# A change to a kernel

A Trainium2 kernel in raw Bass. Each change is traced through the code before it is run; then its result is given, and at the end why.

## The inputs

From the reference program:

~~~python
kernel_name = 'mk_vit_tower_d1_tok_img256_r4_bb9d0c'
~~~

The reference program's inputs, by name, type and shape:

~~~text
x: float32 [32, 64, 75, 3]
L0_tok_A: float32 [75, 75]
L0_tok_W0: float32 [3, 128]
L0_tok_b0: float32 [128]
L0_tok_g0: float32 [128]
L0_tok_be0: float32 [128]
L0_tok_m0: float32 [128]
L0_tok_v0: float32 [128]
L0_tok_W1: float32 [128, 128]
L0_tok_b1: float32 [128]
L0_tok_g1: float32 [128]
L0_tok_be1: float32 [128]
L0_tok_m1: float32 [128]
L0_tok_v1: float32 [128]
L0_tok_W2: float32 [128, 64]
L0_tok_b2: float32 [64]
L0_tok_g2: float32 [64]
L0_tok_be2: float32 [64]
L0_tok_m2: float32 [64]
L0_tok_v2: float32 [64]
L0_attn_ln1_w: float32 [64]
L0_attn_ln1_b: float32 [64]
L0_attn_in_proj_w: float32 [128, 64]
L0_attn_conv_w: float32 [64, 1, 3]
L0_attn_conv_b: float32 [64]
L0_attn_ssm_B: float32 [64, 8]
L0_attn_ssm_C: float32 [64, 8]
L0_attn_ssm_D: float32 [64]
L0_attn_out_proj_w: float32 [64, 64]
L0_attn_ln2_w: float32 [64]
L0_attn_ln2_b: float32 [64]
L0_attn_fc1_w: float32 [256, 64]
L0_attn_fc1_b: float32 [256]
L0_attn_fc2_w: float32 [64, 256]
L0_attn_fc2_b: float32 [64]
L0_ffn_ln1_w: float32 [64]
L0_ffn_ln2_w: float32 [64]
L0_ffn_wq: float32 [64, 64]
L0_ffn_wk: float32 [32, 64]
L0_ffn_wv: float32 [32, 64]
L0_ffn_wo: float32 [64, 64]
L0_ffn_router_w: float32 [8, 64]
L0_ffn_w1: float32 [8, 170, 64]
L0_ffn_w2: float32 [8, 64, 170]
L0_ffn_w3: float32 [8, 170, 64]
~~~

## The kernel

This version passes the check below. Parts that the changes do not touch are left out, as marked.

~~~python
from contextlib import ExitStack
import numpy as np
import concourse.bass as bass
from concourse import mybir
F32 = mybir.dt.float32
F32R = mybir.dt.float32r
BF16 = mybir.dt.bfloat16
ALU = mybir.AluOpType
ACT = mybir.ActivationFunctionType
AX = mybir.AxisListType
P = 128
SEQS, T, V, CIN, C1, C = 32, 64, 75, 3, 128, 64
FRAMES = SEQS * T
TILES = FRAMES // P
PAIRS = TILES // 2
SF = 12
NSTEP = -(-FRAMES // SF)
SUMS = NSTEP * SF
STEPS = 8
GF = STEPS * SF
GTILES = -(-NSTEP // STEPS)
LOOP = 5
REST = NSTEP - LOOP * STEPS
HALF = SF // 2 * V
# ... lines 25 to 28 left out
XR = len(PRODUCTS) * CIN + 3
LOADS = 16 * 3
FFB = 4
NH, HD, NKV, NE = 4, 16, 2, 8
HID = int(8 / 3 * C)
NHID = NE * HID
NHB = -(-NHID // P)
MASKED = -1e30
GT = 4
VW = HD + 1
CHUNK = 2
# ... lines 40 to 53 stand in the diff
def lane_tiles(g):
# ... lines 55 to 72 stand in the diff
        out[name] = (at, n)
        at += n
# ... lines 75 to 77 left out
FIRST = "a"
# ... lines 79 to 86 left out
    first, last = b * P, min((b + 1) * P, NHID) - 1
    return last - first + 1, first // HID, last // HID - first // HID + 1
GCN_AT, GCN_N = offsets(GCN_PARTS)
TAIL_AT, TAIL_N = offsets(TAIL_PARTS)
MOE_AT, MOE_N = offsets(MOE_PARTS)
def program(nc, x, gcn, tail, moe, out):
    ctx = ExitStack()
    with ctx:
        def sb(name, shape, dt=F32):
            return ctx.enter_context(nc.sbuf_tensor(name, shape, dt))
        def sem(name):
            return ctx.enter_context(nc.semaphore(name))
        gcn_sb = sb("gcn_sb", [P, GCN_N])
        tail_sb = sb("tail_sb", [P, TAIL_N])
        moe_sb = sb("moe_sb", [P, MOE_N])
        def g(name, rows=P):
            at, n = GCN_AT[name]
            return gcn_sb[0:rows, at:at + n]
        def w(name, r0=0, r1=P):
            at, n = TAIL_AT[name]
            return tail_sb[r0:r1, at:at + n]
        def m(name, rows=P):
            at, n = MOE_AT[name]
            return moe_sb[0:rows, at:at + n]
# ... lines 111 to 116 stand in the diff
        buf_g = sb("buf_g", [P, GF * V // 2])
# ... lines 118 to 123 left out
        at = 2 * BLOCKS * C1
        h1 = buf_1[0:BR, 0:at].rearrange("v (b k c) -> v b k c", b=2, c=C1)
        h2, h2w = (buf_1[:, at + n * 4 * HALF:at + (n + 1) * 4 * HALF].rearrange("p (b n) -> p b n", b=2)
# ... lines 127 to 131 left out
        mean_a = sb("mean_a", [P, V])
# ... lines 133 to 135 left out
        c2 = sb("c2", [P, 2, C])
        c2_b = sb("c2_b", [P, C])
        w2s = sb("w2s", [P, 2, C])
        w2m = sb("w2m", [P, 2])
        bn_e = sb("bn_e", [P, C1 + 1 + C])
        bn_t = sb("bn_t", [P, 2, C1 + 1 + C])
        h_tok = sb("h_tok", [P, TILES, C])
# ... lines 143 to 145 left out
        n_tok = sb("n_tok", [P, TILES, C])
        d_tok = sb("d_tok", [P, TILES, C])
# ... lines 148 to 153 stand in the diff
        n_ch = sb("n_ch", [P, LANES, GC])
        xc_pad = sb("xc_pad", [P, LANES, 2 * GT, T + 2])
        xc_tok = sb("xc_tok", [P, LANES, GP, P])
        bc = sb("bc", [P, 8])
        bcs = sb("bcs", [P, 1])
# ... lines 159 to 170 left out
        at = n_s + 5 * n_l
# ... lines 172 to 183 left out
        hh = buf_g[:, 0:NHB * CT].rearrange("p (b n) -> p b n", b=NHB)
        act_h = buf_g[:, NHB * CT:(NHB + 2) * CT].rearrange("p (b n) -> p b n", b=2)
        eo = buf_1[:, 0:CHUNK * NE * C].rearrange("p (t n) -> p t n", t=CHUNK)
# ... lines 187 to 194 stand in the diff
        mean_summed, mean_ready = sem("mean_summed"), sem("mean_ready")
        inverse_ready, guess_ready = sem("inverse_ready"), sem("guess_ready")
        w0_ready, w1g_high, w1g_low, bn1_ready, w2_ready = (
            sem("w0_ready"), sem("w1g_high"), sem("w1g_low"), sem("bn1_ready"), sem("w2_ready"))
        g_high = sem("g_high")
# ... lines 200 to 203 left out
        h2_free, h2w_free = sem("h2_free"), sem("h2w_free")
        pad_zero, vb_zero, vb_ones = sem("pad_zero"), sem("vb_zero"), sem("vb_ones")
        wh_ready, wl_ready = sem("wh_ready"), sem("wl_ready")
        def lanes(name):
            return [sem(f"{name}_{n}") for n in range(LANES)]
        h_summed, norm_ready, norm_turned, norm_ch = (
            lanes("h_summed"), lanes("norm_ready"), lanes("norm_turned"), lanes("norm_ch"))
        xz_summed, xc_copied, conv_ready, xc_silu, z_silu = (
            lanes("xz_summed"), lanes("xc_copied"), lanes("conv_ready"), lanes("xc_silu"), lanes("z_silu"))
        xc_turned, xc_tok_ready, cum_summed, yz_ready, mix_summed, h_new_ready = (
            lanes("xc_turned"), lanes("xc_tok_ready"), lanes("cum_summed"), lanes("yz_ready"),
            lanes("mix_summed"), lanes("h_new_ready"))
        fc1_summed, gelu_ready, fc2_summed = lanes("fc1_summed"), lanes("gelu_ready"), lanes("fc2_summed")
        qk_summed, qk_ready, kf_summed, kb_ready, v_summed, v_ready = (
            lanes("qk_summed"), lanes("qk_ready"), lanes("kf_summed"), lanes("kb_ready"), lanes("v_summed"),
            lanes("v_ready"))
        s_summed, s_masked, s_shifted, exp_ready, pt_turned, pt_ready = (
            lanes("s_summed"), lanes("s_masked"), lanes("s_shifted"), lanes("exp_ready"), lanes("pt_turned"),
            lanes("pt_ready"))
        pv_summed, y_ready, y_turned, y_ch, wo_summed, x4_ready = (
            lanes("pv_summed"), lanes("y_ready"), lanes("y_turned"), lanes("y_ch"), lanes("wo_summed"),
# ... lines 225 to 231 stand in the diff
            sem("eo_summed"), sem("eo_gated"), sem("out_ready"), sem("stored"))
        pool_chain = sem("pool_chain")
        dve_chain = sem("dve_chain")
# ... lines 235 to 237 left out
        gx_ps = ps[0:GF, 7, 0:CIN * V]
        def split(ap, a):
            return ap.rearrange("p (a b) -> p a b", a=a)
# ... lines 241 to 243 left out
        def _(sp):
# ... lines 245 to 277 left out
            for c in range(CHUNKS):
                tiles = slice(CHUNK * c, CHUNK * (c + 1))
                sp.wait_ge(out_ready, c + 1)
                sp.dma_start(out.rearrange("(j p) c -> p j c", p=P)[:, tiles, :],
                             y_tok[:, tiles, :]).then_inc(stored, 16)
            sp.wait_ge(stored, 16 * CHUNKS)
        @block.tensor
# ... lines 285 to 290 stand in the diff
                mm.then_inc(gx_summed, 1)
# ... lines 292 to 334 left out
            def tile(i, steps):
                at = i * STEPS
                for s in range(steps or STEPS):
# ... lines 338 to 348 left out
                        pe.wait_ge(g_ready, 2 * (at + s + 1))
# ... lines 350 to 360 stand in the diff
                    mm = pe.transpose(ps[:, bank_of(g), p * P:(p + 1) * P], src[:, j:j + 2, :], ident)
                mm.then_inc(done, 1)
            def last_layer(g):
                pe.wait_ge(h2w_free, 2 + steps_for(g))
# ... lines 365 to 374 stand in the diff
                                   w2s[:].rearrange("p a c -> p (a c)"), start=True, stop=True)
# ... lines 376 to 379 left out
            def mixer_in(g):
# ... lines 381 to 467 left out
            def values(g):
                pe.wait_ge(pt_ready[g % LANES], 2 * (g // LANES) + 2)
                for k in range(GP):
                    for par in range(2):
                        for q in range(2):
                            for kv in range(NKV):
                                at = (((k * 2 + q) * 2 + par) * NKV + kv) * 2 * VW
                                o = ((k * 2 + par) * NKV + kv) * 2 * VW
                                b = k * NKV + kv
                                mm = pe.matmul(ps[q * T:(q + 1) * T, bank_of(g), o:o + 2 * VW],
                                               sm[:, g % LANES, par, b * P + q * T:b * P + (q + 1) * T],
                                               vb[:, g % LANES, at:at + 2 * VW], start=True, stop=True)
                mm.then_inc(pv_summed[g % LANES], 1)
# ... lines 481 to 489 left out
            def turn_tokens(g):
# ... lines 491 to 495 left out
            def router(g):
                pe.wait_ge(f_ready[g % LANES], g // LANES + 1)
                for k in range(GT):
                    j = g * GT + k
# ... lines 500 to 553 stand in the diff
                rows = block_of_hidden(b)[0]
                if c % 2 == 0 and b == 0:
                    g = c * CHUNK // GT
                    pe.wait_ge(f_ready[g % LANES], g // LANES + 1)
                for bank, hi, lo, done, free in ((0, w1_h, w1_l, e1_summed, silu_ready),
# ... lines 559 to 562 left out
                    part = slice(b * P, b * P + rows)
                    tokens = f_r[:, c * CT:(c + 1) * CT]
                    pe.matmul(o, hi[:, part], tokens, start=True, stop=False)
                    pe.matmul(o, lo[:, part], tokens, start=False, stop=True).then_inc(done, 1)
            def down(k):
                c, b = divmod(k, NHB)
                rows, e, ne = block_of_hidden(b)
# ... lines 570 to 583 stand in the diff
                    mm.then_inc(eo_summed, 1)
            with pe.Fori(0, LOOP) as i:
# ... lines 586 to 588 left out
            done = 0
            for j in range(MOE_BLOCKS + LAG):
                if j < MOE_BLOCKS:
# ... lines 592 to 605 stand in the diff
                    act.wait_ge(g_summed, 2 * k + v + 1)
                    act.activation(gh[:, par, v * HALF:(v + 1) * HALF], g_ps[:, v, :], ACT.Copy).then_inc(g_high, 1)
# ... lines 608 to 617 left out
            def rsqrt_guess(t):
                guesses[0] += 1
                act.wait_ge(inverse_ready, guesses[0])
                act.activation(t, t, ACT.Sqrt).then_inc(guess_ready, 1)
# ... lines 622 to 642 left out
            def norm_scale(n, g, scale, bias=None):
                act.wait_ge(norm_turned[g % LANES], 3 * (g // LANES) + n + 1)
                if bias is None:
                    act.activation(n_ch[:, g % LANES, :], ps[:, bank_of(g), 0:GC], ACT.Copy,
                                   scale=scale).then_inc(norm_ch[g % LANES], 1)
# ... lines 648 to 655 stand in the diff
                               ps[:, bank_of(g), 0:GC].rearrange("p (q t) -> p q t", t=T),
                               ACT.Copy).then_inc(xc_copied[g % LANES], 1)
            def silu_z(g):
                act.activation(z_ch[:, g % LANES, :], ps[:, bank_of(g), GC:2 * GC],
                               ACT.Silu).then_inc(z_silu[g % LANES], 1)
# ... lines 661 to 697 left out
            def tokens_high(g):
                act.wait_ge(f_turned[g % LANES], g // LANES + 1)
                act.activation(f_r[:, g * GT * P:(g + 1) * GT * P], ps[:, bank_of(g), :], ACT.Copy,
                               scale=w("rms2_w")).then_inc(f_high[g % LANES], 1)
# ... lines 702 to 755 stand in the diff
                    if s == 0:
                        act.wait_ge(moe_loaded, 16)
# ... lines 758 to 765 stand in the diff
            def silu(k):
                rows = block_of_hidden(k % NHB)[0]
                act.wait_ge(e1_summed, k + 1)
                if k >= 2:
                    act.wait_ge(hh_ready, k - 1)
# ... lines 771 to 826 stand in the diff
                pool.wait_ge(resid_ready, c * CHUNK // GT + 1)
                n = NE * C // 2
                while n >= C:
# ... lines 830 to 839 stand in the diff
            def link(ins):
                chain[0] += 1
                ins.then_inc(dve_chain, 1)
                dve.wait_ge(dve_chain, chain[0])
            def bcast(ap, n):
                return ap.rearrange("p (a o) -> p a o", o=1).to_broadcast([ap.shape[0], ap.shape[1], n])
# ... lines 846 to 852 stand in the diff
                dve.tensor_tensor(part[2], gx_rest[:], part[1], ALU.subtract).then_inc(gx_part2, 1)
            dve.wait_ge(gcn_loaded, 16)
            bn0, bn1, bn2 = g("bn0", XR), g("bn1"), g("bn2")
# ... lines 856 to 859 left out
            def rsqrt(e, t, invert=True):
                guesses[0] += 1
                if invert:
                    dve.reciprocal(t[:, 0, :], e).then_inc(inverse_ready, 1)
                dve.wait_ge(guess_ready, guesses[0])
                link(dve.tensor_tensor(t[:, 1, :], t[:, 0, :], t[:, 0, :], ALU.mult))
                link(dve.scalar_tensor_tensor(out=t[:, 1, :], in0=t[:, 1, :], scalar=-0.5, in1=e,
                                              op0=ALU.mult, op1=ALU.mult))
                link(dve.scalar_tensor_tensor(out=t[:, 1, :], in0=t[:, 1, :], scalar=1.5, in1=t[:, 0, :],
                                              op0=ALU.add, op1=ALU.mult))
# ... lines 870 to 873 left out
            def bn_shift(s, c, bn, n):
                link(dve.tensor_tensor(s, s, bn[:, 0:n], ALU.mult))
                link(dve.tensor_tensor(c, bn[:, 2 * n:3 * n], bn[:, 3 * n:4 * n], ALU.subtract))
                link(dve.tensor_tensor(c, c, s, ALU.mult))
                return dve.tensor_tensor(c, c, bn[:, 4 * n:5 * n], ALU.add)
# ... lines 879 to 939 left out
            def tiles(t, g):
                return t[:, tiles_of(g), :]
            def tile_cols(t, g):
                return tiles(t, g).rearrange("p j c -> p (j c)")
            def row(ap):
# ... lines 945 to 963 stand in the diff
                mean = row_a[:, tiles_of(g)]
# ... lines 965 to 967 left out
            def both_tokens(g):
                return ps[:, bank_of(g), :].rearrange("p (j a c) -> p j a c", a=2, c=C)
            def h_tokens(g):
# ... lines 971 to 979 stand in the diff
            cw = w("conv_w")
            def convolve(g):
# ... lines 982 to 992 left out
            def gate_y(g):
# ... lines 994 to 998 left out
                dve.tensor_tensor(cw_ch[:, g % LANES, :], cv, z_ch[:, g % LANES, :],
                                  ALU.mult).then_inc(yz_ready[g % LANES], 1)
            def add_mixer(g):
                dve.wait_ge(mix_summed[g % LANES], g // LANES + 1)
# ... lines 1003 to 1008 stand in the diff
                dve.tensor_tensor(tile_cols(h_new, g), tile_cols(h_tok, g), ps[:, bank_of(g), 0:GC],
                                  ALU.add).then_inc(h_new_ready[g % LANES], 1)
                dve.wait_ge(h_new_ready[g % LANES], g // LANES + 1)
# ... lines 1012 to 1039 left out
            def add_attention(g):
                dve.wait_ge(wo_summed[g % LANES], g // LANES + 1)
                dve.tensor_tensor(tile_cols(x_new, g), tile_cols(x_tok, g), ps[:, bank_of(g), 0:GC],
                                  ALU.add).then_inc(x4_ready[g % LANES], 1)
# ... lines 1044 to 1050 stand in the diff
                                  .to_broadcast([P, GT, 2, C]), ALU.mult).then_inc(norm_ready[g % LANES], 1)
            def tokens_low(g):
                cols = slice(g * GT * P, (g + 1) * GT * P)
# ... lines 1054 to 1089 left out
            def router_gates(g):
# ... lines 1091 to 1095 left out
                link(dve.tensor_tensor(b, b, e, ALU.mult))
                o1, o2 = own(oh1, g), own(oh2, g)
# ... lines 1098 to 1188 stand in the diff
            def hidden(k):
                b = k % NHB
                rows = block_of_hidden(b)[0]
# ... lines 1192 to 1195 left out
            def weigh(c, t):
                j = c * CHUNK + t
                if t == 0:
                    dve.wait_ge(eo_summed, c + 1)
# ... lines 1200 to 1206 stand in the diff
                if j < MOE_BLOCKS:
                    hidden(j)
                c, left = divmod(j - LAG, NHB)
                if left == NHB - 1 and c >= 0:
# ... lines 1211 to 1218 stand in the diff
    tok = lambda n: f["L0_tok_" + n]
    at = lambda n: f["L0_attn_" + n]
# ... lines 1221 to 1290 left out
    w2 = np.zeros((P, NHB, 2, C), np.float32)
    for b in range(NHB):
        rows, e, _ = block_of_hidden(b)
# ... lines 1294 to 1311 left out
~~~

## The check

Each version is built for the chip and then run in the instruction-level simulator with its race detector on. The run must end, and the outputs must be finite and agree with the reference within bounds. A version can fail by a data race, a semaphore race, a deadlock, NaN or inf, wrong values, a read of memory that it has not written, or a refusal by the build. The simulator fills memory that was never written with NaN and refuses most reads of bytes that still belong to an earlier tile.

## Change 1, to the kernel above

~~~diff
--- before.py
+++ after.py
@@ -40,14 +40,13 @@
 CT = CHUNK * P
 WARM_START = 4
 NG = TILES // GT
-BASES = (5, 60, 115)
 GP = GT // 2
 GC = GP * P
 PIECES = 4
+PARTS = 3
 CHUNKS = TILES // CHUNK
 MOE_BLOCKS = CHUNKS * NHB
 LAG = 3
-LAST_UNIT = 59
 LANES = 2
 def tiles_of(g):
     return slice(g * GT, (g + 1) * GT)
@@ -55,18 +54,48 @@
     return slice(g % LANES * GT, (g % LANES + 1) * GT)
 def steps_for(g):
     return -(-(g + 1) * GT * P // SF)
-def units_beside(s):
-    return [(g, s - base) for g, base in enumerate(BASES) if 0 <= s - base <= LAST_UNIT]
-def units_in_tail(k):
-    first = REST - BASES[2]
-    out = [(2, first + k)] if 0 <= k <= LAST_UNIT - first else []
-    return out + [(3, u) for u in range(LAST_UNIT + 1) if 3 + u * 9 // 8 == k]
+PLACES = dict(
+    last_layer=0, h_tokens=1, rsqrt_0=1, h_residual=2, normalise_0=3, turn_0=4, scale_0=5, mixer_in=5, x_norm_0=5,
+    copy_xc=6, convolve=6, silu=7, turn_xc=8, skip=8, copy_tok=9, running_sums=9, gate_y=10, mixer_out=11,
+    add_mixer=12, square_1=13, rsqrt_1=13, add_x=14, normalise_1=15, turn_1=16, scale_1=17, fc1_a=17, gelu_a=18,
+    fc1_b=19, gelu_b=20, fc2=21, add_mlp=22, square_2=23, rsqrt_2=23, normalise_2=25, turn_2=26, x_norm_2=26,
+    scale_2=27, qk_0=27, rotate_0=28, qk_1=29, rotate_1=30, fold=31, keys_a=32, keys_b=33, make_values=34,
+    copy_values=35, scores_0=36, mask_0=37, shift_0=38, scores_1=38, exp_0=39, mask_1=39, shift_1=40, probs_0=40,
+    copy_p0=41, exp_1=41, probs_1=42, copy_p1=43, values=44, divide=45, turn_y=46, copy_y=47, project=47,
+    add_attention=48, rsqrt_3=48, residual=49, scale_twice=50, turn_tokens=51, tokens_high=52, tokens_low=53,
+    router=54, logits=55, router_exp=56, softmax=57, first=58, second=59, gates=60)
+WRITES_BANK = ("last_layer", "turn_0", "mixer_in", "turn_xc", "running_sums", "mixer_out", "turn_1", "fc1_a", "fc1_b",
+               "fc2", "turn_2", "qk_0", "qk_1", "fold", "make_values", "scores_0", "scores_1", "probs_0", "probs_1",
+               "values", "turn_y", "project", "turn_tokens", "router")
+def places_from(base):
+    return {name: base + at for name, at in PLACES.items()}
+def places_beside_gx(base):
+    out, late = {}, 0
+    for at in range(max(PLACES.values()) + 1):
+        here = [name for name, a in PLACES.items() if a == at]
+        for name in here:
+            if name not in WRITES_BANK:
+                out[name] = base + at + late
+        for name in here:
+            if name in WRITES_BANK:
+                while (base + at + late) % STEPS in (STEPS - 1, 0):
+                    late += 1
+                out[name] = base + at + late
+    return out
+WHEN = (places_from(5), places_beside_gx(49), places_from(90), places_from(REST + 4))
+def last_write(g, s):
+    before = [name for name in WRITES_BANK if WHEN[g][name] <= s]
+    return before[-1] if before else None
 def bank_of(g):
-    return 7 if g == NG - 1 else 6
+    return 6 + g % LANES
 def down_lag(k):
     return LAG + 1 if k % NHB == 0 else LAG
-def chunk_bank(c):
-    return 6 if c == CHUNKS - 2 else 4
+RING = (6, 4, 5)
+def tile_bank(n):
+    return 4 + n % 2 if n < 4 else RING[(n - 4) % 3]
+def tile_in_bank(n):
+    before = [k for k in range(n) if tile_bank(k) == tile_bank(n)]
+    return before[-1] if before else None
 def offsets(parts):
     at, out = 0, {}
     for name, n in parts:
@@ -111,6 +140,7 @@
         x_tile = sb("x_tile", [V, CIN * GF])
         gx_parts = sb("gx_parts", [GF, 3, CIN, V], BF16)
         gx_rest = sb("gx_rest", [GF, CIN * V])
+        gx_full = sb("gx_full", [GF, CIN * V])
         gx_rows = nc.dram_tensor("gx_rows", (3, CIN, GF, V), BF16).ap()
         buf_ch = sb("buf_ch", [P, LANES, 2 * GP * 2 * NH * T])
         buf_ff = sb("buf_ff", [P, LANES, FFB, GC])
@@ -148,6 +178,7 @@
         y_tok = sb("y_tok", [P, TILES, C])
         q_tok = y_tok
         row_a = sb("row_a", [P, TILES])
+        exponent = sb("exponent", [P, 2, TILES])
         row_s = sb("row_s", [P, TILES])
         row_v = sb("row_v", [P, 2, TILES])
         row_t = sb("row_t", [P, 2, 2, TILES])
@@ -187,8 +218,8 @@
         ps = ctx.enter_context(nc.psum_tensor("ps", [P, 8, 512], F32))
         gcn_loaded, tail_loaded, moe_loaded = sem("gcn_loaded"), sem("tail_loaded"), sem("moe_loaded")
         gcn_rest_loaded, x_loaded = sem("gcn_rest_loaded"), sem("x_loaded")
-        gx_summed, gx_part0, gx_left, gx_part1, gx_part2 = (
-            sem("gx_summed"), sem("gx_part0"), sem("gx_left"), sem("gx_part1"), sem("gx_part2"))
+        gx_summed, gx_copied, gx_part0, gx_left, gx_part1, gx_part2 = (
+            sem("gx_summed"), sem("gx_copied"), sem("gx_part0"), sem("gx_left"), sem("gx_part1"), sem("gx_part2"))
         ones_ready, rows_stored = sem("ones_ready"), sem("rows_stored")
         pad_rows = sem("pad_rows")
         rows_loaded = [sem("rows_loaded_a"), sem("rows_loaded_b")]
@@ -225,7 +256,7 @@
             lanes("x4_ready"))
         f_turned, f_high, lg_summed, lg_ready, lexp_ready = (
             lanes("f_turned"), lanes("f_high"), lanes("lg_summed"), lanes("lg_ready"), lanes("lexp_ready"))
-        f_ready = lanes("f_ready")
+        f_ready, h_read, squared, scaled = lanes("f_ready"), lanes("h_read"), lanes("squared"), lanes("scaled")
         resid_ready = sem("resid_ready")
         e1_summed, e3_summed, silu_ready, hh_ready, eo_summed, eo_gated, out_ready, stored = (
             sem("e1_summed"), sem("e3_summed"), sem("silu_ready"), sem("hh_ready"),
@@ -285,6 +316,8 @@
         def _(pe):
             def gx_sums(j):
                 pe.wait_ge(x_loaded, 16 * (j + 1))
+                if not (isinstance(j, int) and j == 0):
+                    pe.wait_ge(gx_copied, j)
                 for c in range(CIN):
                     mm = pe.matmul(gx_ps[:, c * V:(c + 1) * V], x_tile[:, c * GF:(c + 1) * GF], g("at", V),
                                    start=True, stop=True)
@@ -350,11 +383,12 @@
                     pe.wait_ge(h2_ready, at + s + 1)
                     layer1(s % 2)
                     if s % STEPS == 0 and not (steps and s + STEPS > steps):
-                        pe.wait_ge(gx_part2, i + s // STEPS + 1)
+                        if steps and last_write(1, s):
+                            bank_read(1, last_write(1, s))
                         gx_sums(i + s // STEPS + 1)
                     if steps:
-                        for g, u in units_beside(s):
-                            unit(g, u)
+                        for grp in range(NG):
+                            pieces(grp, s)
             def turn_pairs(src, g, done):
                 for p in range(GP):
                     j = g * GT + 2 * p
@@ -365,10 +399,8 @@
                 if g == 0:
                     pe.wait_ge(tail_loaded, 16)
                     pe.wait_ge(w2_ready, 1)
-                elif bank_of(g) == 7:
-                    pe.wait_ge(gx_part2, GTILES)
-                else:
-                    pe.wait_ge(lg_ready[(g - 1) % LANES], 2 * ((g - 1) // LANES) + 1)
+                if g >= LANES:
+                    pe.wait_ge(lg_ready[g % LANES], 2 * (g // LANES) - 1)
                 for k in range(GT):
                     j = g * GT + k
                     mm = pe.matmul(ps[:, bank_of(g), k * 2 * C:(k + 1) * 2 * C], sums[:, j * P:(j + 1) * P],
@@ -500,54 +532,97 @@
                     mm = pe.matmul(ps[:, bank_of(g), k * NE:(k + 1) * NE], f_r[:, j * P:(j + 1) * P].bitcast(F32),
                                    w("router"), start=True, stop=True)
                 mm.then_inc(lg_summed[g % LANES], 1)
-            def unit(g, u):
-                if u == 0:
+            def bank_read(g, name):
+                k, n = g // LANES, g % LANES
+                if name == "last_layer":
+                    pe.wait_ge(h_read[n], k + 1)
+                if name in ("turn_0", "turn_1", "turn_2"):
+                    pe.wait_ge(norm_ch[n], 3 * k + ("turn_0", "turn_1", "turn_2").index(name) + 1)
+                if name == "mixer_in":
+                    pe.wait_ge(z_silu[n], k + 1)
+                if name == "turn_xc":
+                    pe.wait_ge(xc_tok_ready[n], k + 1)
+                if name == "running_sums":
+                    pe.wait_ge(yz_ready[n], k + 1)
+                if name == "mixer_out":
+                    pe.wait_ge(squared[n], 4 * k + 2)
+                if name == "fc1_a":
+                    pe.wait_ge(gelu_ready[n], FFB * k + 2)
+                if name == "fc1_b":
+                    pe.wait_ge(gelu_ready[n], FFB * k + 4)
+                if name == "fc2":
+                    pe.wait_ge(h_new_ready[n], k + 1)
+                if name in ("qk_0", "qk_1"):
+                    pe.wait_ge(qk_ready[n], 2 * k + ("qk_0", "qk_1").index(name) + 1)
+                if name == "fold":
+                    pe.wait_ge(kb_ready[n], 2 * k + 2)
+                if name == "make_values":
+                    pe.wait_ge(v_ready[n], 2 * k + 2)
+                if name in ("scores_0", "scores_1"):
+                    pe.wait_ge(s_masked[n], 2 * k + ("scores_0", "scores_1").index(name) + 1)
+                if name in ("probs_0", "probs_1"):
+                    pe.wait_ge(pt_ready[n], 2 * k + ("probs_0", "probs_1").index(name) + 1)
+                if name == "values":
+                    pe.wait_ge(y_ready[n], k + 1)
+                if name == "turn_y":
+                    pe.wait_ge(y_ch[n], k + 1)
+                if name == "project":
+                    pe.wait_ge(x4_ready[n], k + 1)
+                if name == "turn_tokens":
+                    pe.wait_ge(f_ready[n], k + 1)
+                if name == "router":
+                    pe.wait_ge(lg_ready[n], 2 * k + 1)
+            def pieces(g, s):
+                at = WHEN[g]
+                if bank_of(g) == 7 and any(at[name] == s for name in WRITES_BANK):
+                    pe.wait_ge(gx_copied, min(LOOP + 2 + s // STEPS, GTILES))
+                if at["last_layer"] == s:
                     last_layer(g)
-                if u == 5:
+                if at["turn_0"] == s:
                     turn_norm(0, g)
-                if u == 6:
+                if at["mixer_in"] == s:
                     mixer_in(g)
-                if u == 9:
+                if at["turn_xc"] == s:
                     turn_xc(g)
-                if u == 10:
+                if at["running_sums"] == s:
                     running_sums(g)
-                if u == 12:
+                if at["mixer_out"] == s:
                     mixer_out(g)
-                if u == 17:
+                if at["turn_1"] == s:
                     turn_norm(1, g)
-                if u == 18:
+                if at["fc1_a"] == s:
                     fc1(g, 0)
-                if u == 20:
+                if at["fc1_b"] == s:
                     fc1(g, 1)
-                if u == 21:
+                if at["fc2"] == s:
                     fc2(g)
-                if u == 26:
+                if at["turn_2"] == s:
                     turn_norm(2, g)
-                if u == 27:
+                if at["qk_0"] == s:
                     queries_keys(g, 0)
-                if u == 29:
+                if at["qk_1"] == s:
                     queries_keys(g, 1)
-                if u == 31:
+                if at["fold"] == s:
                     fold_keys(g)
-                if u == 34:
+                if at["make_values"] == s:
                     make_values(g)
-                if u == 35:
+                if at["scores_0"] == s:
                     scores(g, 0)
-                if u == 37:
+                if at["scores_1"] == s:
                     scores(g, 1)
-                if u == 39:
+                if at["probs_0"] == s:
                     turn_probs(g, 0)
-                if u == 41:
+                if at["probs_1"] == s:
                     turn_probs(g, 1)
-                if u == 42:
+                if at["values"] == s:
                     values(g)
-                if u == 44:
+                if at["turn_y"] == s:
                     turn_y(g)
-                if u == 45:
+                if at["project"] == s:
                     project_y(g)
-                if u == 50:
+                if at["turn_tokens"] == s:
                     turn_tokens(g)
-                if u == 53:
+                if at["router"] == s:
                     router(g)
             def up(k):
                 c, b = divmod(k, NHB)
@@ -570,14 +645,13 @@
                 pe.wait_ge(hh_ready, k + 1)
                 if k == 0:
                     pe.wait_ge(h2_ready, NSTEP + 1)
-                if b == 0 and chunk_bank(c) == 6:
-                    for g in (NG - 2, NG - 1):
-                        pe.wait_ge(lg_ready[g % LANES], 2 * (g // LANES) + 1)
                 for t in range(CHUNK):
-                    if b == 0 and c and chunk_bank(c) == 4:
-                        before = c - 1 if chunk_bank(c - 1) == 4 else c - 2
-                        pe.wait_ge(eo_gated, CHUNK * before + t + 1)
-                    mm = pe.matmul(ps[:, chunk_bank(c) + t, e * C:(e + ne) * C], hh[0:rows, b, t * P:(t + 1) * P],
+                    n = CHUNK * c + t
+                    if b == 0 and tile_in_bank(n) is not None:
+                        pe.wait_ge(eo_gated, tile_in_bank(n) + 1)
+                    elif b == 0 and tile_bank(n) == 6:
+                        pe.wait_ge(lg_ready[0], 2 * (NG // LANES) - 1)
+                    mm = pe.matmul(ps[:, tile_bank(n), e * C:(e + ne) * C], hh[0:rows, b, t * P:(t + 1) * P],
                                    m("w2", rows)[:, b * 2 * C:(b * 2 + ne) * C], start=(b == 0),
                                    stop=(b == NHB - 1), skip_group_check=True)
                 if b == NHB - 1:
@@ -592,14 +666,16 @@
                     up(j)
                 while done < MOE_BLOCKS and done + down_lag(done) <= j:
                     down(done)
-                    for grp, u in units_in_tail(done):
-                        unit(grp, u)
+                    for grp in range(NG):
+                        pieces(grp, REST + done)
                     done += 1
         @block.scalar
         def _(act):
             def gx_copy(j):
                 act.wait_ge(gx_summed, j + 1)
-                act.activation(gx_parts[:, 0, :, :].rearrange("f c v -> f (c v)"), gx_ps,
+                act.activation(gx_full[:], gx_ps, ACT.Copy).then_inc(gx_copied, 1)
+                act.wait_ge(gx_copied, j + 1)
+                act.activation(gx_parts[:, 0, :, :].rearrange("f c v -> f (c v)"), gx_full[:],
                                ACT.Copy).then_inc(gx_part0, 1)
             def g_copy(k, par):
                 for v in range(2):
@@ -648,8 +724,6 @@
                 else:
                     act.activation(n_ch[:, g % LANES, :], ps[:, bank_of(g), 0:GC], ACT.Identity, bias=bias,
                                    scale=scale).then_inc(norm_ch[g % LANES], 1)
-            def row_guess(g, norms=1):
-                rsqrt_guess(row_t[:, 0, 0:norms, tiles_of(g)])
             def copy_xc(g):
                 act.wait_ge(xz_summed[g % LANES], g // LANES + 1)
                 act.activation(xc_pad[:, g % LANES, 0:GT, 2:T + 2],
@@ -702,54 +776,48 @@
             def router_exp(g):
                 act.wait_ge(lg_ready[g % LANES], 2 * (g // LANES + 1))
                 act.activation(ep[:, lane_tiles(g), :], lg[:, lane_tiles(g), :], ACT.Exp).then_inc(lexp_ready[g % LANES], 1)
-            def unit(g, u):
-                if u == 0 and g == 0:
+            def pieces(g, s):
+                at = WHEN[g]
+                if at["last_layer"] == s and g == 0:
                     act.wait_ge(tail_loaded, 16)
                     act.wait_ge(pad_zero, 1)
                     act.wait_ge(vb_ones, 2)
-                if u == 3:
-                    row_guess(g, 2)
-                if u == 6:
+                if at["scale_0"] == s:
                     norm_scale(0, g, w("ln1_w"), w("ln1_b"))
-                if u == 7:
+                if at["copy_xc"] == s:
                     copy_xc(g)
-                if u == 8:
+                if at["silu"] == s:
                     silu_z(g)
                     silu_xc(g)
-                if u == 10:
+                if at["copy_tok"] == s:
                     copy_xc_tok(g)
-                if u == 15:
-                    row_guess(g)
-                if u == 18:
+                if at["scale_1"] == s:
                     norm_scale(1, g, w("ln2_w"), w("ln2_b"))
-                if u == 19:
+                if at["gelu_a"] == s:
                     gelu(g, 0)
-                if u == 21:
+                if at["gelu_b"] == s:
                     gelu(g, 1)
-                if u == 24:
-                    row_guess(g, 2)
-                if u == 27:
+                if at["scale_2"] == s:
                     norm_scale(2, g, w("rms1_w"))
-                if u == 32:
+                if at["keys_a"] == s:
                     key_blocks(g, 0)
-                if u == 33:
+                if at["keys_b"] == s:
                     key_blocks(g, 1)
-                if u == 35:
+                if at["copy_values"] == s:
                     copy_values(g)
-                if u == 38:
+                if at["exp_0"] == s:
                     exponents(g, 0)
-                if u == 40:
+                if at["copy_p0"] == s:
                     probs_copy(g, 0)
+                if at["exp_1"] == s:
                     exponents(g, 1)
-                if u == 42:
+                if at["copy_p1"] == s:
                     probs_copy(g, 1)
-                if u == 45:
+                if at["copy_y"] == s:
                     y_copy(g)
-                if u == 48:
-                    row_guess(g)
-                if u == 51:
+                if at["tokens_high"] == s:
                     tokens_high(g)
-                if u == 55:
+                if at["router_exp"] == s:
                     router_exp(g)
             def beside(s):
                 if s < PIECES:
@@ -758,8 +826,8 @@
                     hi, name = ((w1_h, "w1"), (w3_h, "w3"))[s // 2]
                     half = slice(s % 2 * NHID // 2, (s % 2 + 1) * NHID // 2)
                     act.activation(hi[:, half], m(name)[:, half], ACT.Copy).then_inc(wh_ready, 1)
-                for g, u in units_beside(s):
-                    unit(g, u)
+                for grp in range(NG):
+                    pieces(grp, s)
             with act.Fori(0, LOOP) as i:
                 tile(i, 0)
             tile(LOOP, REST)
@@ -771,56 +839,87 @@
                 act.activation(act_h[0:rows, k % 2, :], ps[0:rows, k % 2, 0:CT], ACT.Silu).then_inc(silu_ready, 1)
             for j in range(MOE_BLOCKS):
                 silu(j)
-                for grp, u in units_in_tail(j - LAG):
-                    unit(grp, u)
+                for grp in range(NG if j >= LAG else 0):
+                    pieces(grp, REST + j - LAG)
         @block.gpsimd
         def _(pool):
             pool.memset(w0_b[:], 0.0).then_inc(pad_rows, 1)
             pool.memset(gxr, 1.0).then_inc(ones_ready, 1)
             pool.memset(xc_pad[:, :, :, 0:2], 0.0).then_inc(pad_zero, 1)
+            pool.memset(exponent[:], -0.5)
             spread = vb[:].rearrange("p l (n e v) -> p (l n) e v", e=2, v=VW)
             pool.memset(vb[:], 0.0).then_inc(vb_zero, 1)
             pool.wait_ge(vb_zero, 1)
             for a in range(2):
                 pool.memset(spread[a * T:(a + 1) * T, :, a, HD:VW], 1.0).then_inc(vb_ones, 1)
             pool.wait_ge(vb_ones, 2)
+            def weigh(par):
+                for n in range(PARTS):
+                    cols = slice(n * SF // PARTS, (n + 1) * SF // PARTS)
+                    a = pool.tensor_tensor(split(h2w[:, par, :], SF)[:, cols, :], split(h2[:, par, :], SF)[:, cols, :],
+                                           mean_a[:].rearrange("p (a v) -> p a v", a=1).to_broadcast([P, SF // PARTS, V]),
+                                           ALU.mult)
+                a.then_inc(h2_free, 1)
             def tile(i, steps, rest):
                 for s in range(steps):
                     k = i * STEPS + s
                     pool.wait_ge(h2_ready, k + 2)
                     pool.wait_ge(h2w_free, k + 1)
-                    pool.tensor_tensor(split(h2w[:, s % 2, :], SF), split(h2[:, s % 2, :], SF),
-                                       mean_a[:].rearrange("p (a v) -> p a v", a=1).to_broadcast([P, SF, V]),
-                                       ALU.mult).then_inc(h2_free, 1)
+                    weigh(s % 2)
                     if rest:
                         beside(s)
+            chain = [0]
+            def link(ins):
+                chain[0] += 1
+                ins.then_inc(pool_chain, 1)
+                pool.wait_ge(pool_chain, chain[0])
             def weights_low(n):
                 hi, lo, name = ((w1_h, w1_l, "w1"), (w3_h, w3_l, "w3"))[n // PIECES]
                 piece = slice(n % PIECES * NHID // PIECES, (n % PIECES + 1) * NHID // PIECES)
                 pool.wait_ge(wh_ready, n // 2 + 1)
                 pool.tensor_tensor(lo[:, piece], m(name)[:, piece], hi[:, piece].bitcast(F32),
                                    ALU.subtract).then_inc(wl_ready, 1)
+            def rsqrt(g, n, eps, then=None):
+                rows = tiles_of(g)
+                pool.wait_ge(squared[g % LANES], 4 * (g // LANES) + n + 1)
+                if then is not None:
+                    link(pool.tensor_scalar(row_v[:, 1, rows], row_s[:, rows], (1.0 + then) / C, eps * then,
+                                            ALU.mult, ALU.add))
+                link(pool.tensor_scalar(row_v[:, 0, rows], row_s[:, rows], 1.0 / C, eps, ALU.mult, ALU.add))
+                norms = 1 if then is None else 2
+                e, y, t = row_v[:, 0:norms, rows], row_t[:, 0, 0:norms, rows], row_t[:, 1, 0:norms, rows]
+                link(pool.tensor_tensor(y, e, exponent[:, 0:norms, rows], ALU.pow))
+                link(pool.tensor_tensor(t, y, y, ALU.mult))
+                link(pool.tensor_tensor(t, t, e, ALU.mult))
+                link(pool.tensor_scalar(t, t, -0.5, 1.5, ALU.mult, ALU.add))
+                pool.tensor_tensor(t, t, y, ALU.mult).then_inc(scaled[g % LANES], 1)
             def residual(g):
                 pool.wait_ge(x4_ready[g % LANES], g // LANES + 1)
                 pool.tensor_tensor(h_tok[:, tiles_of(g), :], x_new[:, tiles_of(g), :], h_new[:, tiles_of(g), :],
                                    ALU.add).then_inc(resid_ready, 1)
+            def pieces(g, s):
+                at = WHEN[g]
+                if at["rsqrt_0"] == s:
+                    rsqrt(g, 0, 1e-5, 1e-5)
+                if at["rsqrt_1"] == s:
+                    rsqrt(g, 1, 1e-5)
+                if at["rsqrt_2"] == s:
+                    rsqrt(g, 2, 1e-5, 1e-6)
+                if at["rsqrt_3"] == s:
+                    rsqrt(g, 3, 1e-6)
+                if at["residual"] == s:
+                    residual(g)
             def beside(s):
                 if 4 <= s < 4 + 2 * PIECES:
                     weights_low(s - 4)
-                for g, u in units_beside(s):
-                    if u == 48:
-                        residual(g)
+                for grp in range(NG):
+                    pieces(grp, s)
             pool.wait_ge(mean_ready, 1)
             pool.nop().then_inc(h2_free, 2)
             pool.nop().then_inc(h2_ready, 1)
             with pool.Fori(0, LOOP) as i:
                 tile(i, STEPS, False)
             tile(LOOP, REST - 1, True)
-            chain = [0]
-            def link(ins):
-                chain[0] += 1
-                ins.then_inc(pool_chain, 1)
-                pool.wait_ge(pool_chain, chain[0])
             def expert_sum(c):
                 two = slice(CHUNK * c, CHUNK * (c + 1))
                 pool.wait_ge(eo_gated, CHUNK * (c + 1))
@@ -830,10 +929,12 @@
                     link(pool.tensor_tensor(eo[:, :, 0:n], eo[:, :, 0:n], eo[:, :, n:2 * n], ALU.add))
                     n //= 2
                 pool.tensor_tensor(y_tok[:, two, :], eo[:, :, 0:C], h_tok[:, two, :], ALU.add).then_inc(out_ready, 1)
-            for c in range(CHUNKS):
-                if c * CHUNK == (NG - 2) * GT or c * CHUNK == (NG - 1) * GT:
-                    residual(c * CHUNK // GT)
-                expert_sum(c)
+            beside(REST - 1)
+            for k in range(MOE_BLOCKS + 1):
+                for grp in range(NG):
+                    pieces(grp, REST + k)
+                if k and k % NHB == 0:
+                    expert_sum(k // NHB - 1)
         @block.vector
         def _(dve):
             chain = [0]
@@ -846,7 +947,7 @@
             def gx_left_parts(j):
                 dve.wait_ge(gx_part0, j + 1)
                 part = [gx_parts[:, n, :, :].rearrange("f c v -> f (c v)") for n in range(3)]
-                dve.tensor_tensor(gx_rest[:], gx_ps, part[0], ALU.subtract).then_inc(gx_left, 1)
+                dve.tensor_tensor(gx_rest[:], gx_full[:], part[0], ALU.subtract).then_inc(gx_left, 1)
                 dve.wait_ge(gx_left, j + 1)
                 dve.tensor_copy(part[1], gx_rest[:]).then_inc(gx_part1, 1)
                 dve.wait_ge(gx_part1, j + 1)
@@ -945,19 +1046,7 @@
                 return ap.rearrange("p (a c) -> p a c", a=1).to_broadcast([P, GT, C])
             def mean_square(src, g):
                 link(dve.tensor_tensor(tiles(q_tok, g), src, src, ALU.mult))
-                link(dve.tensor_reduce(row_s[:, tiles_of(g)], tiles(q_tok, g), AX.X, ALU.add))
-            def row_inverse(g, eps, then=None):
-                rows = tiles_of(g)
-                norms = 1
-                if then is not None:
-                    norms = 2
-                    dve.tensor_scalar(row_v[:, 1, rows], row_s[:, rows], (1.0 + then) / C, eps * then,
-                                      ALU.mult, ALU.add)
-                link(dve.tensor_scalar(row_v[:, 0, rows], row_s[:, rows], 1.0 / C, eps, ALU.mult, ALU.add))
-                dve.reciprocal(row_t[:, 0, 0:norms, rows], row_v[:, 0:norms, rows]).then_inc(inverse_ready, 1)
-            def row_rsqrt(g, norms=1):
-                rows = tiles_of(g)
-                rsqrt(row_v[:, 0:norms, rows], row_t[:, :, 0:norms, rows], False)
+                dve.tensor_reduce(row_s[:, tiles_of(g)], tiles(q_tok, g), AX.X, ALU.add).then_inc(squared[g % LANES], 1)
             def times_row(src, dst, g, norm=0):
                 return dve.tensor_tensor(dst, src, bcast(row_t[:, 1, norm, tiles_of(g)], C), ALU.mult)
             def centre(src, g):
@@ -971,9 +1060,10 @@
                 dve.wait_ge(h_summed[g % LANES], g // LANES + 1)
                 link(dve.tensor_tensor(tiles(d_tok, g), both_tokens(g)[:, :, 1, :], row(c2[:, 1, :]), ALU.add))
             def h_residual(g):
-                link(dve.tensor_tensor(tiles(h_tok, g), both_tokens(g)[:, :, 0, :], row(c2_b[:]), ALU.add))
-            def normalise(g, norms=1):
-                row_rsqrt(g, norms)
+                dve.tensor_tensor(tiles(h_tok, g), both_tokens(g)[:, :, 0, :], row(c2_b[:]),
+                                  ALU.add).then_inc(h_read[g % LANES], 1)
+            def normalise(g, n, norms=1):
+                dve.wait_ge(scaled[g % LANES], 4 * (g // LANES) + n + 1)
                 times_row(tiles(d_tok, g), tiles(n_tok, g), g, norms - 1).then_inc(norm_ready[g % LANES], 1)
             def layer_norm_x(g):
                 link(times_row(tiles(d_tok, g), tiles(x_tok, g), g))
@@ -1003,6 +1093,7 @@
                 link(dve.tensor_tensor(tile_cols(x_new, g), tile_cols(x_tok, g), ps[:, bank_of(g), 0:GC], ALU.add))
                 centre(tiles(x_new, g), g)
             def add_x(g):
+                dve.wait_ge(h_read[g % LANES], g // LANES + 1)
                 link(dve.tensor_tensor(tiles(h_tok, g), tiles(h_tok, g), tiles(x_new, g), ALU.add))
             def add_mlp(g):
                 dve.wait_ge(fc2_summed[g % LANES], g // LANES + 1)
@@ -1044,7 +1135,7 @@
                 dve.wait_ge(x4_ready[g % LANES], g // LANES + 1)
                 mean_square(tiles(x_new, g), g)
             def scale_twice(g):
-                row_rsqrt(g)
+                dve.wait_ge(scaled[g % LANES], 4 * (g // LANES) + 4)
                 dve.tensor_tensor(n_twice[:, g % LANES, :, :, :],
                                   tiles(x_new, g).rearrange("p j (a c) -> p j a c", a=1).to_broadcast([P, GT, 2, C]),
                                   row_t[:, 1, 0, tiles_of(g)].rearrange("p (j a c) -> p j a c", a=1, c=1)
@@ -1098,91 +1189,91 @@
                 link(dve.tensor_tensor(o1, o1, bcast(a, NE), ALU.mult))
                 link(dve.tensor_tensor(o2, o2, bcast(b, NE), ALU.mult))
                 link(dve.tensor_tensor(tiles(gate, g), o1, o2, ALU.add))
-            def prepare():
-                link(bn_shift(s2, c2[:, 0, :], bn2, C))
-                link(dve.tensor_tensor(w2s[:, 0, :], g("w2"), s2, ALU.mult))
-                for n, t in enumerate((w2s, c2)):
-                    link(dve.tensor_reduce(w2m[:, n:n + 1], t[:, 0, :], AX.X, ALU.add))
-                    link(dve.scalar_tensor_tensor(out=t[:, 1, :], in0=w2m[:, n:n + 1].to_broadcast([P, C]), scalar=-1.0 / C,
+            def prepare(n):
+                if n == 0:
+                    link(bn_shift(s2, c2[:, 0, :], bn2, C))
+                    link(dve.tensor_tensor(w2s[:, 0, :], g("w2"), s2, ALU.mult))
+                if n in (1, 2):
+                    t = (w2s, c2)[n - 1]
+                    link(dve.tensor_reduce(w2m[:, n - 1:n], t[:, 0, :], AX.X, ALU.add))
+                    link(dve.scalar_tensor_tensor(out=t[:, 1, :], in0=w2m[:, n - 1:n].to_broadcast([P, C]), scalar=-1.0 / C,
                                                   in1=t[:, 0, :], op0=ALU.mult, op1=ALU.add))
-                dve.nop().then_inc(w2_ready, 1)
-                dve.wait_ge(tail_loaded, 16)
-                link(dve.tensor_tensor(c2_b[:], c2[:, 0, :], w("fc2_b"), ALU.add))
-                link(dve.tensor_tensor(bc[:], w("ssm_b"), w("ssm_c"), ALU.mult))
-                link(dve.tensor_reduce(bcs[:], bc[:], AX.X, ALU.add))
-            def unit(g, u):
-                if u == 1:
+                if n == 2:
+                    dve.nop().then_inc(w2_ready, 1)
+                    dve.wait_ge(tail_loaded, 16)
+                if n == 3:
+                    link(dve.tensor_tensor(c2_b[:], c2[:, 0, :], w("fc2_b"), ALU.add))
+                    link(dve.tensor_tensor(bc[:], w("ssm_b"), w("ssm_c"), ALU.mult))
+                    link(dve.tensor_reduce(bcs[:], bc[:], AX.X, ALU.add))
+            def pieces(g, s):
+                at = WHEN[g]
+                if at["h_tokens"] == s:
                     h_tokens(g)
                     mean_square(tiles(d_tok, g), g)
-                if u == 2:
-                    row_inverse(g, 1e-5, 1e-5)
+                if at["h_residual"] == s:
                     h_residual(g)
-                if u == 4:
-                    normalise(g, 2)
-                if u == 6:
+                if at["normalise_0"] == s:
+                    normalise(g, 0, 2)
+                if at["x_norm_0"] == s:
                     layer_norm_x(g)
-                if u == 7:
+                if at["convolve"] == s:
                     convolve(g)
-                if u == 9:
+                if at["skip"] == s:
                     skip(g)
-                if u == 11:
+                if at["gate_y"] == s:
                     gate_y(g)
-                if u == 13:
+                if at["add_mixer"] == s:
                     add_mixer(g)
-                if u == 14:
+                if at["square_1"] == s:
                     mean_square(tiles(d_tok, g), g)
-                    row_inverse(g, 1e-5)
-                if u == 16:
-                    normalise(g)
-                if u == 17:
+                if at["add_x"] == s:
                     add_x(g)
-                if u == 22:
+                if at["normalise_1"] == s:
+                    normalise(g, 1)
+                if at["add_mlp"] == s:
                     add_mlp(g)
-                if u == 23:
+                if at["square_2"] == s:
                     mean_square(tiles(d_tok, g), g)
-                    row_inverse(g, 1e-5, 1e-6)
-                if u == 25:
-                    normalise(g, 2)
-                if u == 26:
+                if at["normalise_2"] == s:
+                    normalise(g, 2, 2)
+                if at["x_norm_2"] == s:
                     layer_norm_x(g)
-                if u == 28:
+                if at["rotate_0"] == s:
                     rotate(g, 0)
-                if u == 30:
+                if at["rotate_1"] == s:
                     rotate(g, 1)
-                if u == 36:
+                if at["mask_0"] == s:
                     mask(g, 0)
-                if u == 37:
+                if at["shift_0"] == s:
                     shift(g, 0)
-                if u == 38:
+                if at["mask_1"] == s:
                     mask(g, 1)
-                if u == 39:
+                if at["shift_1"] == s:
                     shift(g, 1)
-                if u == 43:
+                if at["divide"] == s:
                     divide(g)
-                if u == 46:
+                if at["add_attention"] == s:
                     add_attention(g)
-                if u == 47:
-                    row_inverse(g, 1e-6)
-                if u == 49:
+                if at["scale_twice"] == s:
                     scale_twice(g)
-                if u == 52:
+                if at["tokens_low"] == s:
                     tokens_low(g)
-                if u == 54:
+                if at["logits"] == s:
                     router_logits(g)
-                if u == 56:
+                if at["softmax"] == s:
                     router_softmax(g)
-                if u == 57:
+                if at["first"] == s:
                     router_first(g)
-                if u == 58:
+                if at["second"] == s:
                     router_second(g)
-                if u == 59:
+                if at["gates"] == s:
                     router_gates(g)
             def beside(s):
-                if s == 0:
-                    prepare()
+                if s < 4:
+                    prepare(s)
                 if s + 2 < REST:
-                    for k, u in units_beside(s + 2):
-                        unit(k, u)
+                    for k in range(NG):
+                        pieces(k, s + 2)
             with dve.Fori(0, LOOP) as i:
                 tile(i, 0)
             tile(LOOP, REST)
@@ -1200,7 +1291,7 @@
                     if c:
                         dve.wait_ge(out_ready, c)
                 dve.tensor_tensor(eo[:, t, :].rearrange("p (e c) -> p e c", e=NE),
-                                  ps[:, chunk_bank(c) + t, :].rearrange("p (e c) -> p e c", e=NE),
+                                  ps[:, tile_bank(j), :].rearrange("p (e c) -> p e c", e=NE),
                                   gate[:, j, :].rearrange("p (e c) -> p e c", c=1).to_broadcast([P, NE, C]),
                                   ALU.mult).then_inc(eo_gated, 1)
             for j in range(MOE_BLOCKS + LAG):
@@ -1211,8 +1302,8 @@
                     weigh(c, 0)
                 if left == 0 and 0 < c:
                     weigh(c - 1, 1)
-                for k, u in units_in_tail(j - LAG):
-                    unit(k, u)
+                for k in range(NG if j >= LAG else 0):
+                    pieces(k, REST + j - LAG)
             weigh(CHUNKS - 1, 1)
 def layout(inputs):
     f = {k: np.asarray(v) for k, v in inputs.items()}
~~~

### Trace

1. The hunks in order.
 - `PLACES`, `WRITES_BANK` and `WHEN` replace `BASES`. `bank_of` becomes `6 + g % LANES`, and `RING` and `tile_bank` replace `chunk_bank`.
 - New SBUF tensors are `gx_full` and `exponent`. New semaphores are `gx_copied`, `h_read`, `squared` and `scaled`.
 - PE: `gx_sums` waits on `gx_copied` and `bank_read`, and no longer on `gx_part2`. `last_layer` waits on the `lg_ready` of its lane. `pieces` replaces `unit`, and `down` rotates over banks 6, 4, 5.
 - ACT: `gx_copy` goes through `gx_full`, and the row guesses go.
 - Pool: `weigh` is cut into three, and `rsqrt` is done with `ALU.pow`. `residual` moves into `pieces`.
 - DVE: `mean_square` increments `squared`, `normalise` waits on `scaled`, and `prepare` is spread over four steps.

2. Constants. NSTEP is 171, REST 131, GTILES 22, NG 4, NHB 11, CHUNKS 8 and MOE_BLOCKS 88. Group 0 occupies places 5 to 65, group 2 places 90 to 150, and group 3 places 135 to 195, which are tail k = 4 to 64.

3. Group 1 starts at 49 and bank writes avoid residues 7 and 0 mod 8. Writes fall at 49, 53, 54, 57, 58, 60, 65, 66, 68, 70, 75, 76, 78. `fold` would be at 80 and moves to 81. `make_values` is 84, `scores_0` 86, `scores_1` 88 becomes 89, probs 91 and 93. `values` 95 becomes 97, then 99, 100, `turn_tokens` 104 becomes 105, and `router` 108. The group ends at 114, before group 3's 135. Lanes do not overlap.

4. Are the sums ready when `last_layer` runs? It needs 43, 86, 128 and 171 steps, which are rest steps 3, 46, 88 and 131. The places 5, 49, 90 and 135 lie after these, and the `h2w_free` wait remains.

5. Bank 7 now holds both `gx_ps` and group 1. Before a write, PE waits `gx_copied` for `min(LOOP + 2 + s // STEPS, GTILES)`. At s = 49 this is 13, and `gx_sums(12)` ran at s = 48, so the thirteenth copy is meant. At s = 120 `gx_sums(21)` gives 22, and the tail is capped at 22. The counts match, and ACT's copy is now the only reader of `gx_ps`, since DVE reads `gx_full[:]`.

6. In the other direction `gx_sums` waits on the reader of the last group-1 write:
 - s = 56: `mixer_in` (54), `z_silu`;
 - 64: `mixer_out`, `squared` 2; 72: `fc2`, `h_new_ready`; 80: `qk_1`, `qk_ready` 2;
 - 88: `scores_0`, `s_masked` 1; 96: `probs_1`, `pt_ready` 2;
 - 104: `project`, `x4_ready`; 112 and 120: `router`, `lg_ready` 1.
 Each printed reader is the last of its bank: for `mixer_out`, `squared` follows `add_mixer` on DVE.

7. Can that wait lock? All but s = 56 have a reader placed at an earlier step. At 56, `silu` is also place 56, so PE step 56 waits for ACT step 56 before `gx_sums(13)`. If ACT ran `gx_copy(13)` before its `beside(56)`, both would wait for ever. The call of `gx_copy` in ACT's `tile` is left out. PE already waited for ACT in the same step, since `scale_0` and `mixer_in` share a place. This point stays open, and the printed lines show no cycle.

8. `gx_full` is rewritten by `gx_copy(j)`, which waits `gx_summed`. Can DVE still be reading copy j-1? `gx_sums(i + s // STEPS + 1)` stands after the layer work of a step in the preceding tile. That tile's rows come through `gx_rows` from all three parts, hence after DVE's subtraction. The row loads and PE's use of them are partly left out, but DVE's part 1 and part 2 must precede the rows that PE consumes.

9. Pool `rsqrt`. `exponent` is memset before `pool.wait_ge(vb_ones, 2)`, so its bytes are written, and each core works on its own partitions in order. Does the arithmetic hold? y = e^-0.5, t = y(1.5 - 0.5·e·y²), written to `row_t[:, 1]`, which `times_row` reads. Scale and eps match the removed `row_inverse`. Every dependent step is linked, and `chain` is now defined before use. All operands are SBUF. The Trainium skill does not say whether `pow` is accepted on this engine.

10. Counts of `squared`: `h_tokens`, `square_1`, `square_2`, `add_attention`, four per group, and `scaled` likewise. Rewriting `row_s` follows a wait on the previous `scaled`. Pool's rewriting of `row_t` follows a later `squared`, after DVE's reads in queue order plus that completion.

11. Schedule: `rsqrt_0` is place 1 on Pool, while `normalise_0`, place 3, runs in DVE step base + 1 because of `pieces(k, s + 2)`. Pool step base + 1 needs `h2_ready` for that step, and `h2w_free` only two steps back. The order of `beside` in DVE's step is left out, but DVE formerly waited there for ACT's step s + 1, a later one.

12. `h_residual` loses its link. `add_x` waits `h_read`, and the first overwrite of the bank, `turn_0`, follows `norm_ready` after it on DVE. `prepare(3)` writes `c2_b` at DVE step 3, and `h_tokens` is at DVE step 4. `w2_ready` comes at DVE step 2, before PE step 5 needs it.

13. `weigh(par)` has 12 columns in three slices of 4. Its increment sits on the last, and each core takes them in order, so h2w is whole at `h2_free`.

14. Expert banks. Tiles 0 to 3 use 4, 5, 4, 5, then 6, 4, 5, 6. Tile 2 waits gated 1, tile 3 waits 2, and `weigh(0, 1)` is at DVE j = 14 against PE j = 15. Tile 4 (bank 6) waits `lg_ready[0]` 3, the first of group 2. Tile 5 waits 3, tile 6 waits 4, tile 7 waits 5. From chunk 3 the earlier tile is n - 3, at most `weigh(c - 1, 0)`, which DVE reaches at left = 10, before the next chunk's `down`. `weigh` reads `tile_bank(j)`, the same map.

15. Tail on Pool. `expert_sum(0)` is at k = 11, needing DVE j = 14, which runs `weigh(0, 1)` before pieces 11. Residuals 3 and 4 come at k = 8 and 53, before chunks 4 (k = 55) and 6 (k = 77). Group 3's gates come at k = 64 and its first weighing at 76. Group 3's `f_ready` (k = 57) precedes `up(66)`. `beside(REST - 1)` closes the boundary step.

16. Forecast: no fault follows from the printed lines. The riskiest new access is bank 7 shared by the gx sums and group 1, closed by `pe.wait_ge(gx_copied, min(LOOP + 2 + s // STEPS, GTILES))` and `bank_read`. The remaining danger is a lock at s = 56, then a refused `pow`. The version is expected to pass.

Verdict before the run: it passes the check (chance of passing: 70 in 100).

### Result

The version passed the check. It also gave the right result on a Trainium2 chip.

## Why change 1 passed

A near version failed with a data race:

~~~text
RaceCondition: Single-core race (core 0)
READ(moe_sb) without proper synchronization with prior op WRITE(moe_sb) which is Activation instruction #803, but this READ is only synchronized with Activation instructions through #801.
Prior Instruction I-7252 : ACT Activation wait:S[s_shifted_0]>=3 out=[dt.float32@moe_sb_set:[[4128, 128], [1, 512]]] in=[dt.float32@moe_sb_set:[[4128, 128], [1, 512]], 0, 0.25, 0] func=ActivationFunctionType.Exp  update:S[exp_ready_0]++1
[cut]
~~~

From that version to this one:

~~~diff
--- before.py
+++ after.py
@@ -840,5 +840,5 @@
             for j in range(MOE_BLOCKS):
                 silu(j)
-                for grp in range(NG):
+                for grp in range(NG if j >= LAG else 0):
                     pieces(grp, REST + j - LAG)
         @block.gpsimd
@@ -1303,5 +1303,5 @@
                 if left == 0 and 0 < c:
                     weigh(c - 1, 1)
-                for k in range(NG):
+                for k in range(NG if j >= LAG else 0):
                     pieces(k, REST + j - LAG)
             weigh(CHUNKS - 1, 1)
~~~

The place where it could most easily have broken is the start of the tail on ACT and DVE. There `j` runs from 0 while the pieces take `REST + j - LAG`. REST is 131 and LAG 3, so j = 0, 1, 2 would give places 128, 129 and 130, which `beside` has already issued. `range(NG if j >= LAG else 0)` keeps the first tail place at 131.

The near version lacked this on both engines. Group 2 starts at 90, so ACT at j = 1 repeated `exp_0` (90 + 39 = 129). DVE repeated `shift_0`, `mask_1` and `shift_1`. The message's prior write fits: `Exp` waiting on `S[s_shifted_0]>=3`, which is group 2, half 0, already met by the first pass. It writes the probabilities in place again and adds another `exp_ready_0`. The read is synchronised only through #801, while the write is #803. The reader is not named; likely it is DVE's repeated `shift_0` at j = 0.

The earlier kernel was protected by `units_in_tail`, which returns nothing for negative k through `if 0 <= k <= LAST_UNIT - first`; its group-3 test cannot match there either. Rule, from code and message: each piece must be issued once, since a second write lies outside the counts its readers wait for.

The trace in hindsight. No single step decided it: steps 5, 6, 14 and 15 closed bank 7, the expert banks and the tail order, and their numbers recount correctly. The place the near version shows to be fragile was missed. Step 1 does not list the guard `NG if j >= LAG else 0`, and step 15 checks the tail only from k = 8 on and Pool's `beside(REST - 1)`, not j = 0 to 2 on ACT and DVE.



The result settles the doubts of step 7 (a lock at place 56) and step 9 (`pow` on Pool): this version built, ended and was right on the chip. Steps 7, 8 and 11 rested partly on left-out lines of the `tile` functions.

To carry over. When a per-step schedule is continued into a second loop with a lag, run the first trips with the lag subtracted on every engine. Check that no place already issued by the first loop comes up again, above all when a helper that filtered negative indices has been removed.
